# Graph attention, attention mixing and top-two expert feed-forward over node features

A Trainium2 kernel in raw Bass, and a series of changes to it. Each change is traced through the code, then its result is given.

The kernel bins edges by source window of 128 nodes, scattering records to a DRAM list from Pool, and then walks the list in groups of `GE` = 512 edges with gathered table rows and a running-maximum softmax. Sync loads and stores, Pool stages, scatters and gathers, Scalar evaluates exponentials, square roots and GELU, Tensor transposes and multiplies into eight PSUM banks, and Vector does most of the remaining arithmetic. The node features stay in `xs` through the graph step, the attention mixing and a router with expert feed-forward layers, handled in windows and in batches of `NB` windows. Every engine runs its own queue, and order between them comes only from semaphores that count completed instructions or DMAs. Some counters are seeded by memsets into `none` and `started`, so that the first trips of the pipelined loops find their waits met.

## The inputs

The reference program's inputs, by name, type and shape:

~~~text
x: float32 [6250, 256]
src: int32 [100000]
dst: int32 [100000]
L0_gnn_W_w: float32 [256, 256]
L0_gnn_W_b: float32 [256]
L0_gnn_a_w: float32 [512]
L0_gnn_a_b: float32 [1]
L0_mix_Wq: float32 [256, 256]
L0_mix_Wkv: float32 [512, 256]
L0_mix_Wproj: float32 [256, 256]
L0_mix_bproj: float32 [256]
L0_ffn_router_w: float32 [8, 256]
L0_ffn_w1: float32 [8, 256, 256]
L0_ffn_b1: float32 [8, 256]
L0_ffn_w2: float32 [8, 256, 256]
L0_ffn_b2: float32 [8, 256]
~~~

## The kernel

This version passes the check below. Parts that the changes do not touch are left out, as marked.

~~~python
from contextlib import ExitStack
import concourse.bass as bass
from concourse import mybir
F32 = mybir.dt.float32
I32 = mybir.dt.int32
U16 = mybir.dt.uint16
BF16 = mybir.dt.bfloat16
F16 = mybir.dt.float16
ALU = mybir.AluOpType
ACT = mybir.ActivationFunctionType
AX = mybir.AxisListType
P = 128
ds = bass.ds
def graph_layer(nc, x, src, dst, W_w, W_b, a_w, a_b, Wq, Wkv, Wproj, bproj, router_w, w1, b1, w2, b2, out):
    N, D = x.shape
    E = src.shape[0]
    X = router_w.shape[0]
    H = 8
    DH = D // H
    ALPHA = 0.2
    W = -(-N // P)
    LAST = N - (W - 1) * P
    EC = -(-E // P)
    EFULL = E // EC
    EREST = E - EFULL * EC
    assert EFULL == P - 1 and EREST > 0
    FROM = P - 32
    GT = 4
    GE = GT * P
    GR = 6
    NG = (E + (GE - 1) * W + W - 1) // GE
    NGL = (NG - GR) // GR
    T = NG * GT
    TP = T + -(-EC // P)
    SC = 32
    SH = SC // 2
    FIRST = 4 * SC
    U7 = max(u for u in range(1, 8) if W % u == 0)
    TW = D + 2
    MG = NG
    NB = 4
    FULL = (W - 1) // NB
    REST = W - FULL * NB
    NB = 4
    FULL = (W - 1) // NB
    REST = W - FULL * NB
    SV = 2
    table = nc.dram_tensor("table", [W * P, TW], F32).ap()
    binned = nc.dram_tensor("binned", [P * TP, 2], I32).ap()
    with ExitStack() as ctx:
        def sb(name, shape, dt=F32):
            return ctx.enter_context(nc.sbuf_tensor(name, shape, dt))
        def sem(name):
            return ctx.enter_context(nc.semaphore(name))
# ... lines 55 to 72 left out
        WE = X * 2 * D
# ... lines 74 to 127 left out
        ntc = sb("ntc", [64, 1])
        ntci = sb("ntci", [64, 1], I32)
        tec = sb("tec", [64, 1])
        tsc = sb("tsc", [64, 1])
        sidx = sb("sidx", [P, 2, SH], I32)
        srec = sb("srec", [P, 2, SH, 2], I32)
        stats7 = sb("stats7", [P, U7, 6])
        agg7 = sb("agg7", [P, U7, 2])
        idle = sb("idle", [P, 1])
        rest = sb("rest", [P, 1])
        carry = sb("carry", [P, 1])
        mv = sb("mv", [P, W, 2])
        sd = sb("sd", [P, W])
# ... lines 141 to 165 left out
        G = part(GR, GT, TW)
        Gh = work[:, 0:GR * GT * TW].bitcast(F16).rearrange("p (r j c) -> p r j c", r=GR, j=GT)
        hot = part(GR, GT, P // 2).bitcast(F16)
        V = part(2, GT, P)
        OT = part(2, GT, P)
# ... lines 171 to 175 left out
        U = part(D + 1)
# ... lines 177 to 190 left out
        w4 = sb("w4", [P, GR, GT])
        w4h = sb("w4h", [P, GR, GT], F16)
        w4l = sb("w4l", [P, GR, GT])
        dn = sb("dn", [P, 1])
        rd = sb("rd", [P, 1])
        x2 = (xn[:, :], wh[:, :])
        x2T = (xnT[:, :, :], prod[:, 0, :].rearrange("p (h c) -> p h c", h=2))
        norms = (0, 2, 3)
        lg, ex, sc, one1, one2 = (lst_f[:, n * W * X:(n + 1) * W * X].rearrange("p (w e) -> p w e", e=X)
                                  for n in range(5))
        comb = slot[:, 0:W * X].bitcast(F32).rearrange("p (w e) -> p w e", e=X)
        from_end = sb("from_end", [P, X])
        started = sb("started", [P, 6])
        none = sb("none", [P, 5])
        top, key, tot, rt = cnt, ntf, tend, base
        bank = [ctx.enter_context(nc.psum_tensor(f"bank{n}", [P, 512], F32)) for n in range(8)]
        loaded = {n: sem("loaded_" + n) for n in ("edges", "neighbours", "x", "raw", "weights", "experts", "list")}
        filled, padded = sem("filled"), sem("padded")
        consts = sem("consts")
        masks = sem("masks")
        blank = sem("blank")
        dv = sem("dv")
        counted, r_mask, r_scan, r_set = sem("counted"), sem("r_mask"), sem("r_scan"), sem("r_set")
        prefix, ntc_done, slot_done = sem("prefix"), sem("ntc_done"), sem("slot_done")
# ... lines 215 to 230 left out
        (e_m4, e_fdp, e_hot, e_V, e_VT, e_ml, e_mx, e_cc, e_R, e_gc, e_gg, e_OT, e_EX, e_s1, e_s2,
         e_s3, e_s4, e_w4, e_w4l, e_Sl, e_S, e_A, e_U) = (sem("e_" + k) for k in (
             "m4", "fdp", "hot", "V", "VT", "ml", "mx", "cc", "R", "gc", "gg", "OT", "EX", "s1", "s2",
             "s3", "s4", "w4", "w4l", "Sl", "S", "A", "U"))
        f_dn, f_rd, f_hh, f_x = (sem("f_" + k) for k in ("dn", "rd", "hh", "x"))
        w_hi, w_lo, b_parts = sem("w_hi"), sem("w_lo"), sem("b_parts")
        m_st, m_ag0, m_ag, m_sd, m_rs, m_x2, m_x1, m_xt, m_xhi, m_xlo, m_lg, m_diff, m_ex, m_comb = (
            sem("m_" + k) for k in ("st", "ag0", "ag", "sd", "rs", "x2", "x1", "xt", "xhi", "xlo", "lg", "diff", "ex",
                                    "comb"))
        m_up, m_gelu, m_hi, m_lo, m_y, m_acc, m_out = (
            sem("m_" + k) for k in ("up", "gelu", "hi", "lo", "y", "acc", "out"))
        binned_p = binned.rearrange("(p t) c -> p t c", t=TP)
        assert MG <= 512
        turned, spreads, sums = (0, 6), (1, 7), (2, 3)
        def row(a, n):
            return a.rearrange("(a n) -> a n", a=1).to_broadcast([n, a.shape[0]])
        block = ctx.enter_context(nc.Block())
        @block.sync
        def _(sp):
            a = FROM
            for n, (arr, buf) in enumerate(((src, srci), (dst, dsti))):
                edges = loaded["edges" if n == 0 else "neighbours"]
                sp.dma_start(buf[0:a, :], arr[0:a * EC].rearrange("(p c) -> p c", c=EC)).then_inc(edges, 16)
                sp.wait_ge(padded, 2)
                sp.dma_start(buf[a:EFULL, :], arr[a * EC:EFULL * EC].rearrange("(p c) -> p c", c=EC)
                             ).then_inc(edges, 16)
                sp.dma_start(buf[EFULL:EFULL + 1, 0:EREST], arr[EFULL * EC:E].rearrange("(p c) -> p c", p=1)
                             ).then_inc(edges, 16)
            sp.wait_ge(filled, 1)
            sp.dma_start(xs[:, 0:W - 1, :], x[0:(W - 1) * P, :].rearrange("(w p) c -> p w c", p=P)
                         ).then_inc(loaded["x"], 16)
            sp.dma_start(xs[0:LAST, W - 1, :], x[(W - 1) * P:N, :]).then_inc(loaded["x"], 16)
            sp.wait_ge(filled, 3)
            sp.dma_start(binned_p, lst[:, :, :]).then_inc(blank, 16)
            sp.dma_start(wraw[:, 0:2, :], Wq.rearrange("(h p) c -> p h c", p=P)).then_inc(loaded["raw"], 16)
            sp.dma_start(wraw[:, 2:6, :], Wkv.rearrange("(h p) c -> p h c", p=P)).then_inc(loaded["raw"], 16)
            sp.dma_start(wraw[:, 6:8, :], Wproj.rearrange("(h p) c -> p h c", p=P)).then_inc(loaded["raw"], 16)
            sp.dma_start(rws, router_w).then_inc(loaded["raw"], 16)
            sp.dma_start(b1r, b1).then_inc(loaded["raw"], 16)
            sp.dma_start(wws[:, :, :], W_w.rearrange("(h p) c -> p h c", p=P)).then_inc(loaded["weights"], 16)
            sp.dma_start(wbb[:, :], row(W_b, P)).then_inc(loaded["weights"], 16)
            sp.dma_start(adst[:, :], row(a_w[0:D], P)).then_inc(loaded["weights"], 16)
            sp.dma_start(asrc[:, :], row(a_w[D:2 * D], P)).then_inc(loaded["weights"], 16)
            sp.dma_start(abb[:, :], row(a_b, P)).then_inc(loaded["weights"], 16)
            sp.dma_start(bpb[:, :], row(bproj, P)).then_inc(loaded["weights"], 16)
            sp.wait_ge(n_fd, 2 * W)
            sp.wait_ge(n_hi, W)
            sp.wait_ge(n_lo, W)
            sp.dma_start(table.rearrange("(w p) c -> p w c", p=P), tab[:, :, :]).then_inc(table_out, 16)
            sp.wait_ge(a_qs, W)
            sp.dma_start(stagew_e, w1.rearrange("e (h p) f -> p e h f", p=P)).then_inc(loaded["experts"], 16)
            sp.wait_ge(w_hi, 1)
            sp.wait_ge(w_lo, 1)
            sp.dma_start(stagew_e, w2.rearrange("e (h p) f -> p e h f", p=P)).then_inc(loaded["experts"], 16)
            sp.wait_ge(w_hi, 2)
            sp.wait_ge(w_lo, 2)
            for n in (0, 32):
                sp.dma_start(stageb[n:n + 1, :], b2.rearrange("(a e) d -> a (e d)", a=1)
                             ).then_inc(loaded["experts"], 16)
            sp.wait_ge(scattered[0], 16 * (SH * (EC // SC) + min(SH, EC % SC)))
            sp.wait_ge(scattered[1], 16 * (SH * (EC // SC) + max(0, EC % SC - SH)))
            sp.dma_start(lst[:, :, :], binned_p).then_inc(loaded["list"], 16)
            def result(i, n):
                rows = ds(i * (NB * P), n * P)
                sp.dma_start(out[rows, :].rearrange("(w p) c -> p w c", p=P), xs[:, ds(i * NB, n), :]
                             ).then_inc(m_out, 16)
            with sp.Fori(0, FULL) as i:
                sp.wait_ge(m_acc, i * (NB * X) + (NB * X + NB))
                result(i, NB)
            sp.wait_ge(m_acc, FULL * NB * X + REST * X + NB)
            if REST > 1:
                result(FULL, REST - 1)
            sp.dma_start(out[(W - 1) * P:N, :], xs[0:LAST, W - 1, :]).then_inc(m_out, 16)
            sp.wait_ge(m_out, 16 * (FULL + min(REST, 2)))
        @block.gpsimd
        def _(pool):
            pool.memset(xs[:, W - 1, :], 0.0).then_inc(filled, 1)
            pool.memset(lst[:, :, 0], 0).then_inc(filled, 1)
            pool.memset(lst[:, :, 1], -1).then_inc(filled, 1)
            pool.iota(posf, pattern=[[1, EC]], base=T * P, channel_multiplier=0,
                      allow_small_or_imprecise_dtypes=True).then_inc(consts, 1)
            pool.iota(iotap[:, :], pattern=[[1, P]], base=0, channel_multiplier=0,
                      allow_small_or_imprecise_dtypes=True).then_inc(consts, 1)
# ... lines 314 to 333 left out
            pool.wait_ge(slot_done, 1)
            pool.wait_ge(blank, 16)
            def stage(c, n, b):
                pool.tensor_copy(sidx[:, b, 0:n], slot[:, c]).then_inc(staged[b], 1)
                pool.tensor_copy(srec[:, b, 0:n, :], rec[:, c, :]).then_inc(staged[b], 1)
            def scatter(b, n):
                pool.tensor_tensor(rest[:, :], iotap[:, 0:1], iotap[:, 0:1], ALU.add)
                for j in range(n):
                    pool.indirect_dma_start(binned, bass.IndirectOffsetOnAxis(ap=sidx[:, b, j:j + 1], axis=0),
                                            srec[:, b, j, :], None).then_inc(scattered[b], 16)
            for b in range(2):
                stage(slice(b * SH, (b + 1) * SH), SH, b)
# ... lines 346 to 356 left out
            for b in range(2):
                n = min(SH, EC - full * SC - b * SH)
                if n > 0:
# ... lines 360 to 362 left out
                    scatter(b, n)
            pool.wait_ge(loaded["list"], 16)
            pool.wait_ge(table_out, 16)
            pool.wait_ge(c_in, 1)
            def gather(g, r):
                if not (isinstance(g, int) and g == 0):
                    pool.wait_ge(carried, g)
                pool.wait_ge(listed, g + 1)
                pool.tensor_tensor(carry[:, :], iotap[:, 0:1], iotap[:, 0:1], ALU.add).then_inc(carried, 1)
                for j in range(GT):
                    pool.indirect_dma_start(G[:, r, j, :], None, table,
                                            bass.IndirectOffsetOnAxis(ap=gidx[:, r, j:j + 1], axis=0)
                                            ).then_inc(rows_in[r], 16)
# ... lines 376 to 386 left out
        def _(act):
# ... lines 388 to 398 left out
            def turned_norm(i):
                act.wait_ge(n_xt, i + 1)
                act.copy(xnT[:, :, :], bank[0][:, 0:D].rearrange("p (h c) -> p h c", h=2)).then_inc(n_xnT, 1)
# ... lines 402 to 426 left out
            def queries(i, waits=True):
                if waits:
                    act.wait_ge(a_num, i)
                act.copy(qs[:, :, :], qT[:, :, ds(i * P, P)]).then_inc(a_qs, 1)
            def attended(i):
                act.wait_ge(a_at, i + 1)
                act.copy(attT[:, :, :], bank[6][:, 0:D].rearrange("p (h c) -> p h c", h=2)).then_inc(a_attT, 1)
            queries(0, False)
            with act.Fori(0, W - 1) as i:
# ... lines 436 to 438 left out
            for n in range(2):
                act.wait_ge(loaded["experts"], 16 * (n + 1))
                act.copy(wparts[2 * n], stagew_e).then_inc(w_hi, 1)
            act.wait_ge(loaded["list"], 16)
            act.copy(meta[:, :, 0:GT], lst[:, 0:MG * GT, 1].rearrange("p (g j) -> p g j", j=GT)).then_inc(meta_sb, 1)
            act.wait_ge(meta_sb, 2)
            def group_data(g, r, c):
                act.copy(m4[:, r, 0:GT + 3], meta[:, c, :]).then_inc(e_m4, 1)
            def one_hot_turned(g):
                act.wait_ge(e_ml, g[0] + 1)
                b = g[1] % 2
                act.activation(OT[:, b, :, :], bank[turned[b]][:, :].rearrange("p (j e) -> p j e", j=GT), ACT.Sign
                               ).then_inc(e_OT, 1)
# ... lines 452 to 460 left out
            def exps(g):
                r = g[1] % GR
                act.wait_ge(e_s4, g[0] + 1)
                act.activation(w4[:, r, :], s4[:, r, :], ACT.Exp)
                act.activation(w4h[:, r, :], s4[:, r, :], ACT.Exp).then_inc(e_w4, 1)
            def weights(g, freed=True):
                r = g[1] % GR
                act.wait_ge(e_w4, g[0] + 1)
                if freed:
                    act.wait_ge(e_A, g[0] - 1)
                for j in range(GT):
                    ins = act.activation(Sp[0][:, r % 2, j, :], hot[:, r, j, :], ACT.Copy,
                                         scale=w4[:, r, j:j + 1])
                ins.then_inc(e_S, 1)
            def change(g):
                r = g[1] % GR
                act.wait_ge(e_gc, g[0] + 1)
                act.activation(gg[:, r:r + 1], gc[:, r:r + 1], ACT.Exp, bias=m4[:, r, GT + 1:GT + 2]
                               ).then_inc(e_gg, 1)
            def neighbours(r, c):
                act.copy(gidx[:, r, :], lst[:, c, 0]).then_inc(listed, 1)
            def step(g, r, k, first=False, left=NG):
                if left > 3:
                    values((g + 3, r + 3), k)
                if left > 2:
                    one_hot_turned((g + 2, r + 2))
                if not (first and r < -1) and left > 1:
                    exps((g + 1, r + 1))
                if left > 2:
                    change((g + 2, r + 2))
                if not (first and r < 0):
                    if left > GR:
                        neighbours(r, slice((g + GR) * GT, (g + GR + 1) * GT) if first or left < NG else
                                   ds(g * GT + GR * GT, GT))
                    if left > 4:
                        group_data(g + 4, (r + 4) % GR, slice(g + 4, g + 5) if first or left < NG else ds(g + 4, 1))
                if not (first and r < -1) and left > 1:
                    weights((g + 1, r + 1), not (first and r < 1))
# ... lines 499 to 504 left out
                step(r, r, 16 * GT * (1 + (r + 3) // GR), True)
            with act.Fori(1, NGL) as i:
                for r in range(GR):
                    step(i * GR + r, r, i * (16 * GT) + 16 * GT * (1 + (r + 3) // GR))
            for g in range(NGL * GR, NG):
                step(g, g % GR, 16 * GT * (1 + (g + 3) // GR), left=NG - g)
            act.wait_ge(m_ag, W // U7)
            act.activation(sd[:, :], mv[:, :, 1], ACT.Sqrt, bias=epsc[:, :]).then_inc(m_sd, 1)
            with act.Fori(0, W // U7) as i:
                for u in range(U7):
                    w = i * U7 + u
                    act.wait_ge(m_xt, w + 2)
                    act.wait_ge(m_xlo, w + (0 if u > 1 else 1))
                    act.wait_ge(m_lg, w + (0 if u > 1 else 1))
                    x2t = bank[norms[u % 3]][:, 0:D].rearrange("p (h c) -> p h c", h=2)
                    act.copy(x2p[0][:, :, ds(w * P, P)], x2t)
                    act.copy(x2T[u % 2], x2t).then_inc(m_xhi, 1)
            act.wait_ge(m_diff, 1)
            act.activation(ex, lg, ACT.Exp).then_inc(m_ex, 1)
            act.wait_ge(b_parts, 1)
            def hidden(k, b, e, n):
                act.wait_ge(m_up, k + 1)
                act.wait_ge(m_lo, k + 1)
                for f in range(2):
                    act.activation(hT[:, f, 0:n * P], bank[4 + 2 * b + f][:, 0:n * P], ACT.Gelu,
                                   bias=b1c[:, f, e:e + 1]).then_inc(m_gelu, 1)
                act.wait_ge(m_gelu, k * 2 + 6)
                act.copy(hTp[0][:, b, :, 0:n * P], hT[:, :, 0:n * P]).then_inc(m_hi, 1)
            with act.Fori(0, FULL) as i:
                for e in range(X):
                    act.wait_ge(m_y, i * (NB * X) + (NB * e + NB))
                    hidden(i * X + e, e % 2, e, NB)
            for e in range(X):
                act.wait_ge(m_y, 2 * NB + FULL * NB * X + (REST * (e - 1) if e else -NB))
                hidden(FULL * X + e, e % 2, e, REST)
        @block.tensor
        def _(pe):
            pe.wait_ge(consts, 12)
            pe.wait_ge(loaded["raw"], 16 * 5)
            for n in range(8):
                for h in range(2):
# ... lines 546 to 552 left out
            pe.wait_ge(wt_sb, 10)
            pe.wait_ge(counted, W)
            pe.matmul(bank[7][:, 0:W], before[:, :], cnt[:, :], start=True, stop=True)
            pe.matmul(bank[7][:, 64:64 + W], onesf[:, :], cnt[:, :], start=True, stop=True)
            pe.matmul(bank[7][0:W, 128:129], cnt[:, :], onesf[:, 0:1], start=True, stop=True).then_inc(prefix, 1)
            pe.wait_ge(ntc_done, 1)
            pe.matmul(bank[6][0:W, 0:1], before[0:W, 0:W], ntc[0:W, :], start=True, stop=True).then_inc(prefix, 1)
            pe.wait_ge(loaded["weights"], 16 * 6)
            for h in range(2):
                pe.matmul(bank[4 + h][:, 0:D + 1], kk[:, 0:P], wkvT[:, 0, 0:D + 1], start=True, stop=True)
            def turn_norm(i):
                pe.wait_ge(n_xn, i + 1)
                for h in range(2):
                    mm = pe.transpose(bank[0][:, h * P:(h + 1) * P], xn[:, h * P:(h + 1) * P], ident[:, :])
                mm.then_inc(n_xt, 1)
# ... lines 568 to 602 left out
            def numerators(i):
                pe.wait_ge(a_qs, i + 1)
                for h in range(2):
                    mm = pe.matmul(bank[5][:, 0:D + H], qs[:, h, :], bd[:, h, :], start=(h == 0), stop=(h == 1))
                mm.then_inc(a_num, 1)
# ... lines 608 to 626 left out
            def turn(g, r):
                b = r % 2
                pe.wait_ge(e_V, g + 1)
                for j in range(GT):
                    mm = pe.transpose(bank[turned[b]][:, j * P:(j + 1) * P], V[:, b, j, :], ident[:, :])
                mm.then_inc(e_VT, 1)
            def spread(g, r):
                pe.wait_ge(e_OT, g + 1)
                pe.wait_ge(e_R, g + 1)
                pe.wait_ge(e_m4, g + 1)
                for j in range(GT):
                    mm = pe.matmul(bank[spreads[r % 2]][:, 2 * j:2 * j + 2], OT[:, r % 2, j, :], pr[:, r % GR, :],
                                   start=True, stop=True)
                mm.then_inc(e_EX, 1)
# ... lines 641 to 654 left out
            def step(g, r, first=False, left=NG):
                if not (first and r < 0):
                    total(g, r, first)
                if left > 3:
                    turn(g + 3, r + 3)
                if left > 2:
                    spread(g + 2, r + 2)
# ... lines 662 to 670 left out
            with pe.Fori(0, W // U7) as i:
                for u in range(U7 + 1):
                    w = i * U7 + u
                    if u < U7:
                        pe.wait_ge(m_x2, w + 1)
                        pe.wait_ge(m_xhi, w + (-1 if u > 2 else 1))
                        for h in range(2):
                            mm = pe.transpose(bank[norms[u % 3]][:, h * P:(h + 1) * P],
                                              x2[u % 2][:, h * P:(h + 1) * P], ident[:, :])
                        mm.then_inc(m_xt, 1)
                    if u:
                        pe.wait_ge(m_xhi, w + 1)
                        for h in range(2):
                            mm = pe.matmul(bank[1][:, ds((w - 1) * X, X)], x2T[(u - 1) % 2][:, h, :], rwT[:, h, :],
                                           start=(h == 0), stop=(h == 1))
                        mm.then_inc(m_lg, 1)
            PAIRS = ((0, 0), (0, 1), (1, 0))
            def up(k, b, e, i, n):
                pe.wait_ge(m_gelu, k * 2 + 2)
                for f in range(2):
# ... lines 691 to 696 left out
            def down(k, y, b, e, n):
                pe.wait_ge(m_lo, k + 2)
                for j in range(n):
                    pe.wait_ge(m_acc, y + (NB - (n if e else NB) + j + 1))
                    pe.matmul(bank[j][:, 0:D], onesh, b2p[:, e * D:(e + 1) * D], start=True, stop=False)
                    for f in range(2):
# ... lines 703 to 706 left out
            def batch(i, n, after):
                for e in range(X):
                    if e + 1 < X:
                        up(i * X + (e + 1), (e + 1) % 2, e + 1, i, n)
                    elif after:
                        up(i * X + (e + 1), (e + 1) % 2, 0, i + 1, after)
                    down(i * X + e, i * (NB * X) + n * e, e % 2, e, n)
            pe.wait_ge(b_parts, 1)
            pe.wait_ge(m_xlo, W + 1)
            up(0, 0, 0, 0, NB)
            with pe.Fori(0, FULL - 1) as i:
# ... lines 718 to 721 left out
        def _(dve):
            steps = [0]
            def link(ins):
                steps[0] += 1
                ins.then_inc(dv, 1)
                dve.wait_ge(dv, steps[0])
            def pause():
                dve.memset(idle[:, :], 0.0)
            dve.memset(srci[FROM:P, EREST:EC], (W + 1) * P).then_inc(padded, 1)
            dve.memset(dsti[FROM:P, EREST:EC], 0).then_inc(padded, 1)
            dve.wait_ge(loaded["edges"], 16 * 3)
            dve.wait_ge(consts, 5)
            link(dve.tensor_scalar(slot[:, :], srci, 7, None, ALU.logical_shift_right))
            link(dve.tensor_copy(winb, slot[:, :]))
            with dve.Fori(0, W // U7) as i:
                for u in range(U7):
                    if u:
                        dve.wait_ge(counted, i * U7 + u)
                    dve.tensor_scalar(maskb[:, 0, :], winb, iotap[:, ds(i * U7 + u, 1)], None, ALU.is_equal, ALU.add,
                                      accum_out=cnt[:, ds(i * U7 + u, 1)]).then_inc(counted, 1)
                dve.wait_ge(counted, i * U7 + U7)
            dve.wait_ge(blank, 16)
            dve.wait_ge(loaded["neighbours"], 16 * 3)
            link(dve.tensor_scalar(rec[:, :, 1], srci, P - 1, None, ALU.bitwise_and))
            link(dve.tensor_copy(rec[:, :, 0], dsti))
            dve.wait_ge(prefix, 1)
            link(dve.tensor_scalar(nti[:, :], bank[7][:, 64:64 + W], float(GE - 1), None, ALU.add))
            link(dve.tensor_scalar(nti[:, :], nti[:, :], GE.bit_length() - 1, None, ALU.logical_shift_right))
            link(dve.tensor_scalar(ntf[:, :], nti[:, :], 1.0, None, ALU.max))
            link(dve.tensor_scalar(ntci[0:W, :], bank[7][0:W, 128:129], float(GE - 1), None, ALU.add))
            link(dve.tensor_scalar(ntci[0:W, :], ntci[0:W, :], GE.bit_length() - 1, None, ALU.logical_shift_right))
            dve.tensor_scalar(ntc[0:W, :], ntci[0:W, :], 1.0, None, ALU.max).then_inc(ntc_done, 1)
            dve.wait_ge(ntc_done, 1)
            link(dve.tensor_tensor_scan(tend[:, :], onesf[:, 0:W], ntf[:, :], 0.0, ALU.mult, ALU.add))
# ... lines 756 to 763 left out
                def mask(w, b):
                    dve.tensor_scalar(maskb[:, b, cols], winb[:, cols], iotap[:, ds(w, 1)], None, ALU.is_equal
                                      ).then_inc(r_mask, 1)
# ... lines 767 to 795 left out
            link(dve.tensor_copy(inw[0:W, :], stw[0:W, :]))
            dve.wait_ge(loaded["x"], 32)
            with dve.Fori(0, W // U7) as i:
                for u in range(U7):
# ... lines 800 to 803 left out
                for u in range(U7):
                    dve.bn_aggr(agg7[:, u, :], stats7[:, u, :]).then_inc(stat3, 1)
                dve.wait_ge(stat3, i * U7 + U7)
                pause()
                dve.tensor_copy(mv[:, ds(i * U7, U7), :], agg7[:, :, :]).then_inc(stat2, 1)
                dve.wait_ge(stat2, i + 1)
            dve.wait_ge(std_done, 1)
            dve.reciprocal(rs[:, :], sd[:, :]).then_inc(rstd_done, 1)
            dve.wait_ge(rstd_done, 1)
            link(dve.memset(tabh[:, :, D:D + 1], 1.0))
            link(dve.memset(tabh[:, :, D + 1:D + 2], 0.0))
            dve.wait_ge(loaded["weights"], 16 * 6)
            def normed(i):
                dve.tensor_scalar(xn[:, :], xs[:, ds(i, 1), :].rearrange("p a c -> p (a c)"), mv[:, ds(i, 1), 0],
                                  rs[:, ds(i, 1)], ALU.subtract, ALU.mult).then_inc(n_xn, 1)
            def node(i, more=True):
                dve.wait_ge(n_wh, i + 1)
# ... lines 821 to 863 left out
            def attention(i):
                dve.wait_ge(a_num, i + 1)
                dve.tensor_scalar(dmx[:, :], bank[5][:, D:D + H], 1e-6, None, ALU.max).then_inc(a_dm, 1)
                dve.wait_ge(a_dm, i + 1)
                dve.reciprocal(dinv[:, :], dmx[:, :]).then_inc(a_di, 1)
# ... lines 869 to 873 left out
            def add_projection(i):
                x_i = xs[:, ds(i, 1), :].rearrange("p a c -> p (a c)")
                dve.wait_ge(a_pj, i + 1)
                dve.tensor_tensor(mixs, bank[7][:, 0:D], bpb[:, :], ALU.add).then_inc(a_mix, 1)
                dve.wait_ge(a_mix, i + 1)
                dve.tensor_tensor(x_i, x_i, mixs, ALU.add).then_inc(a_x, 1)
                dve.wait_ge(a_x, i + 1)
# ... lines 881 to 885 left out
            for n in range(2):
                dve.wait_ge(loaded["experts"], 16 * (n + 1))
                dve.wait_ge(w_hi, n + 1)
                dve.tensor_tensor(wparts[2 * n + 1], stagew_e, wparts[2 * n], ALU.subtract).then_inc(w_lo, 1)
            dve.wait_ge(loaded["experts"], 16 * 4)
            link(dve.memset(b2p, 0.0))
            link(dve.tensor_copy(b2p[0:1, :], stageb[0:1, :]))
# ... lines 893 to 903 left out
            def one_hot(g, r, j):
                ins = dve.tensor_scalar(hot[:, r, j, :], iotab[:, :], m4[:, r, j:j + 1], None, ALU.is_equal)
                if j == GT - 1:
                    ins.then_inc(e_hot, 1)
            def largest(g, r):
                dve.wait_ge(e_VT, g + 1)
                dve.tensor_reduce(mloc[:, r:r + 1], bank[turned[r % 2]][:, :], AX.X, ALU.max).then_inc(e_ml, 1)
            def running(g, r):
                dve.wait_ge(e_ml, g + 1)
                dve.scalar_tensor_tensor(mx[:, r:r + 1], mx[:, (r - 1) % GR:(r - 1) % GR + 1],
                                         m4[:, r, GT:GT + 1], mloc[:, r:r + 1], ALU.mult, ALU.max
                                         ).then_inc(e_mx, 1)
            def top_score(g, r):
                dve.wait_ge(e_mx, g + 1)
                dve.scalar_tensor_tensor(cc[:, r:r + 1], mx[:, r:r + 1], coff[:, :], pr[:, r, 0:1],
                                         ALU.subtract, ALU.add).then_inc(e_cc, 1)
            def shift(g, r):
                dve.wait_ge(e_cc, g + 1)
                dve.scalar_tensor_tensor(pr[:, r, 1:2], cc[:, r:r + 1], ALPHA, cc[:, r:r + 1], ALU.mult, ALU.max
                                         ).then_inc(e_R, 1)
            def shift_change(g, r):
                dve.wait_ge(e_R, g + 1)
                dve.tensor_scalar(gc[:, r:r + 1], pr[:, (r - 1) % GR, 1:2], pr[:, r, 1:2], 0.0, ALU.subtract, ALU.min
                                  ).then_inc(e_gc, 1)
            def window_end(g):
                with dve.If(dve.snap(last_group) == g + 1):
                    w = dve.snap(window, min_val=0, max_val=W - 1)
                    dve.wait_ge(e_U, g + 1)
                    dve.tensor_scalar(dn[:, :], U[:, D:D + 1], 1e-30, None, ALU.max).then_inc(f_dn, 1)
                    dve.wait_ge(f_dn, w + 1)
                    dve.reciprocal(rd[:, :], dn[:, :]).then_inc(f_rd, 1)
                    dve.wait_ge(f_rd, w + 1)
                    dve.tensor_scalar(hh, U[:, 0:D], rd[:, :], 0.0, ALU.mult, ALU.max).then_inc(f_hh, 1)
                    dve.wait_ge(f_hh, w + 1)
                    x_w = xs[:, ds(w, 1), :].rearrange("p a c -> p (a c)")
                    dve.tensor_tensor(x_w, x_w, hh, ALU.add).then_inc(f_x, 1)
                    dve.wait_ge(f_x, w + 1)
                    pause()
                    dve.reg_load(last_group, tendi[0:1, ds(w + 1, 1)])
                    dve.reg_add(window, window, 1)
            def add_up(g, r, first=False):
                if not first:
                    dve.wait_ge(e_U, g)
                dve.wait_ge(e_gg, g + 1)
                dve.wait_ge(e_A, g + 1)
                dve.scalar_tensor_tensor(U, U, gg[:, r:r + 1], bank[2 + r % 2][:, 0:D + 1], ALU.mult, ALU.add
                                         ).then_inc(e_U, 1)
            def spread_of(r):
                return bank[spreads[r % 2]][:, 0:2 * GT].rearrange("p (j c) -> p j c", c=2)
            def edge_sum(g, r):
                dve.wait_ge(e_EX, g + 1)
                dve.tensor_tensor(s1[:, r, :], spread_of(r)[:, :, 0], G[:, r, :, D + 1], ALU.add).then_inc(e_s1, 1)
            def edge_score(g, r):
                dve.wait_ge(e_s1, g + 1)
                dve.scalar_tensor_tensor(s2[:, r, :], s1[:, r, :], ALPHA, s1[:, r, :], ALU.mult, ALU.max
                                         ).then_inc(e_s2, 1)
            def less_shift(g, r):
                dve.wait_ge(e_s2, g + 1)
                dve.tensor_tensor(s3[:, r, :], s2[:, r, :], spread_of(r)[:, :, 1], ALU.subtract).then_inc(e_s3, 1)
            def bounded(g, r):
                dve.wait_ge(e_s3, g + 1)
                dve.tensor_scalar(s4[:, r, :], s3[:, r, :], 0.0, None, ALU.min).then_inc(e_s4, 1)
            def second_part(g, r):
                dve.wait_ge(e_w4, g + 1)
                dve.tensor_tensor(w4l[:, r, :], w4[:, r, :], w4h[:, r, :], ALU.subtract).then_inc(e_w4l, 1)
            def weights(g, r, freed):
                dve.wait_ge(e_w4l, g + 1)
                if freed:
                    dve.wait_ge(e_A, g - 1)
                for j in range(GT):
                    ins = dve.tensor_scalar(Sp[1][:, r % 2, j, :], hot[:, r, j, :], w4l[:, r, j:j + 1], None,
                                            ALU.mult)
                ins.then_inc(e_Sl, 1)
            def step(g, r, first=False, left=NG):
                n, nr, s, sr, o, orr = g + 1, (r + 1) % GR, g + 2, (r + 2) % GR, g + 3, (r + 3) % GR
                scored = not (first and r < -1) and left > 1
                shifted = left > 2
                added = not (first and r < 1)
                if left > 3:
                    dve.wait_ge(e_m4, o + 1)
                    if not (first and r < 3):
                        dve.wait_ge(e_S, o - 5)
                        dve.wait_ge(e_Sl, o - 5)
                    for j in range(GT):
                        one_hot(o, orr, j)
                shift_steps = [largest, running, top_score, shift, shift_change] if shifted else []
                score_steps = [edge_sum, edge_score, less_shift, bounded] if scored else []
                for m in range(5):
                    if m < len(shift_steps):
                        shift_steps[m](s, sr)
                    if m < len(score_steps):
                        score_steps[m](n, nr)
                if added:
                    add_up(g - 1, (r - 1) % GR, first and r == 1)
                if scored:
                    second_part(n, nr)
                    weights(n, nr, added)
                if added:
                    window_end(g - 1)
# ... lines 1003 to 1008 left out
                for r in range(GR):
                    step(i * GR + r, r)
            for g in range(NGL * GR, NG):
                step(g, g % GR, left=NG - g)
            add_up(NG - 1, (NG - 1) % GR)
            window_end(NG - 1)
            with dve.Fori(0, W // U7) as i:
                for u in range(U7):
                    dve.bn_stats(stats7[:, u, :], xs[:, ds(i * U7 + u, 1), :].rearrange("p a c -> p (a c)")
                                 ).then_inc(m_st, 1)
                dve.wait_ge(m_st, i * U7 + U7)
                pause()
                for u in range(U7):
                    dve.bn_aggr(agg7[:, u, :], stats7[:, u, :]).then_inc(m_ag0, 1)
                dve.wait_ge(m_ag0, i * U7 + U7)
                pause()
                dve.tensor_copy(mv[:, ds(i * U7, U7), :], agg7[:, :, :]).then_inc(m_ag, 1)
                dve.wait_ge(m_ag, i + 1)
            dve.wait_ge(m_sd, 1)
            dve.reciprocal(rs[:, :], sd[:, :]).then_inc(m_rs, 1)
            dve.wait_ge(m_rs, 1)
            def norm(w, u):
                x_i = xs[:, ds(w, 1), :].rearrange("p a c -> p (a c)")
                dve.wait_ge(m_xt, w + (0 if u > 1 else 1))
                dve.wait_ge(m_x1, w + (0 if u > 1 else 1))
                dve.tensor_scalar(x2[u % 2], x_i, mv[:, ds(w, 1), 0], rs[:, ds(w, 1)], ALU.subtract, ALU.mult
                                  ).then_inc(m_x2, 1)
            def norm_lo(w, u):
                cols = ds(w * P, P)
                dve.wait_ge(m_xhi, w + 2)
                dve.tensor_tensor(x2p[1][:, :, cols], x2T[u % 2], x2p[0][:, :, cols], ALU.subtract
                                  ).then_inc(m_xlo, 1)
            def norm_add(w, u):
                x_i = xs[:, ds(w, 1), :].rearrange("p a c -> p (a c)")
                dve.wait_ge(m_x2, w + 1)
                dve.tensor_tensor(x_i, x_i, x2[u % 2], ALU.add).then_inc(m_x1, 1)
            for n, m in enumerate((m_xt, m_x1, m_xlo, m_lg, m_xhi)):
                dve.memset(none[:, n:n + 1], 0.0).then_inc(m, 1)
            with dve.Fori(0, W // U7) as i:
                for u in range(U7 + 1):
                    w = i * U7 + u
                    if u < U7:
                        norm(w, u)
                    if u:
                        norm_lo(w - 1, u - 1)
                    if u < U7:
                        norm_add(w, u)
            dve.memset(started[:, 1:2], 0.0).then_inc(m_lo, 1)
            dve.memset(started[:, 2:3], 0.0).then_inc(m_gelu, 4)
            dve.memset(started[:, 3:4], 0.0).then_inc(m_y, 2 * NB)
            dve.memset(started[:, 4:5], 0.0).then_inc(m_acc, NB)
            def wide(a):
                return a[:, :].rearrange("p (w a) -> p w a", a=1).to_broadcast([P, W, X])
            keys = from_end[:, :].rearrange("p (a e) -> p a e", a=1).to_broadcast([P, W, X])
            dve.wait_ge(m_lg, W + 1)
            link(dve.tensor_copy(lg, bank[1][:, 0:W * X].rearrange("p (w e) -> p w e", e=X)))
            link(dve.tensor_reduce(top[:, :], lg, AX.X, ALU.max))
            dve.tensor_tensor(lg, lg, wide(top), ALU.subtract).then_inc(m_diff, 1)
            dve.wait_ge(m_diff, 1)
            def largest_of(v, one, value):
                link(dve.tensor_tensor(one, v, value, ALU.is_equal))
                link(dve.tensor_tensor(one, one, keys, ALU.mult))
                link(dve.tensor_reduce(key[:, :], one, AX.X, ALU.max))
                link(dve.tensor_tensor(one, keys, wide(key), ALU.is_equal))
            link(dve.memset(top[:, :], 0.0))
            largest_of(lg, one1, wide(top))
            link(dve.scalar_tensor_tensor(sc, one1, -3e38, lg, ALU.mult, ALU.add))
            link(dve.tensor_reduce(top[:, :], sc, AX.X, ALU.max))
            largest_of(sc, one2, wide(top))
            link(dve.tensor_tensor(one1, one1, one2, ALU.add))
            dve.wait_ge(m_ex, 1)
            link(dve.tensor_reduce(tot[:, :], ex, AX.X, ALU.add))
            link(dve.reciprocal(rt[:, :], tot[:, :]))
            link(dve.tensor_tensor(ex, ex, wide(rt), ALU.mult))
            link(dve.tensor_tensor(sc, ex, one1, ALU.mult))
            link(dve.tensor_reduce(tot[:, :], sc, AX.X, ALU.add))
            link(dve.tensor_scalar(tot[:, :], tot[:, :], 1e-12, None, ALU.max))
            link(dve.reciprocal(rt[:, :], tot[:, :]))
            link(dve.tensor_tensor(comb, sc, wide(rt), ALU.mult))
            def split(k, b, n):
                dve.wait_ge(m_hi, k + 1)
                dve.tensor_tensor(hTp[1][:, b, :, 0:n * P], hT[:, :, 0:n * P], hTp[0][:, b, :, 0:n * P],
                                  ALU.subtract).then_inc(m_lo, 1)
            def add(y, i, e, n):
                for j in range(n):
                    dve.wait_ge(m_y, y + (2 * NB + j + 1))
                    dve.wait_ge(m_acc, y + (NB - (n if e else NB) + j + 1))
                    x_w = xs[:, ds(i * NB + j, 1), :].rearrange("p a c -> p (a c)")
                    dve.scalar_tensor_tensor(x_w, bank[j][:, 0:D], comb[:, ds(i * NB + j, 1), e], x_w,
                                             ALU.mult, ALU.add).then_inc(m_acc, 1)
            def batch(i, n, after):
                for e in range(X):
                    if e + 1 < X:
                        split(i * X + (e + 1), (e + 1) % 2, n)
                    elif after:
                        split(i * X + (e + 1), (e + 1) % 2, after)
                    add(i * (NB * X) + n * e, i, e, n)
            dve.wait_ge(m_x1, W + 1)
            split(0, 0, NB)
            with dve.Fori(0, FULL - 1) as i:
                batch(i, NB, NB)
            batch(FULL - 1, NB, REST)
            batch(FULL, REST, 0)
_INS = ['x', 'src', 'dst', 'L0_gnn_W_w', 'L0_gnn_W_b', 'L0_gnn_a_w', 'L0_gnn_a_b', 'L0_mix_Wq', 'L0_mix_Wkv',
        'L0_mix_Wproj', 'L0_mix_bproj', 'L0_ffn_router_w', 'L0_ffn_w1', 'L0_ffn_b1', 'L0_ffn_w2', 'L0_ffn_b2']
def kernel(**inputs):
# ... lines 1115 to 1120 left out
    for name in _INS:
        a = _np.ascontiguousarray(inputs[name])
        arrays[f"in_{name}_dram"] = a
        args.append(nc.dram_tensor(f"in_{name}_dram", a.shape, _mybir.dt.from_np(a.dtype), kind="ExternalInput").ap())
    shape = inputs['x'].shape
    args.append(nc.dram_tensor("out_dram", shape, _mybir.dt.float32, kind="ExternalOutput").ap())
# ... lines 1127 to 1129 left out
~~~

## The check

Each version is built for the chip and then run in the instruction-level simulator with its race detector on. The run must end, and the outputs must be finite and agree with the reference within bounds. A version can fail by a data race (a PSUM bank conflict among them), a semaphore race, a deadlock, NaN or inf, wrong values, a read of memory that it has not written, or a refusal by the build. The simulator fills memory that was never written with NaN and refuses most reads of bytes that still belong to an earlier tile.

## Change 1, to the kernel above

This one passes the check and is taken as given; a later change starts from it.

~~~diff
--- before.py
+++ after.py
@@ -32,9 +32,9 @@
     NGL = (NG - GR) // GR
     T = NG * GT
     TP = T + -(-EC // P)
-    SC = 32
+    SC = 64
     SH = SC // 2
-    FIRST = 4 * SC
+    FIRST = 2 * SC
     U7 = max(u for u in range(1, 8) if W % u == 0)
     TW = D + 2
     MG = NG
@@ -194,7 +194,7 @@
         dn = sb("dn", [P, 1])
         rd = sb("rd", [P, 1])
         x2 = (xn[:, :], wh[:, :])
-        x2T = (xnT[:, :, :], prod[:, 0, :].rearrange("p (h c) -> p h c", h=2))
+        x2T = [xnT[:, :, :]] + [prod[:, n, :].rearrange("p (h c) -> p h c", h=2) for n in range(2)]
         norms = (0, 2, 3)
         lg, ex, sc, one1, one2 = (lst_f[:, n * W * X:(n + 1) * W * X].rearrange("p (w e) -> p w e", e=X)
                                   for n in range(5))
@@ -514,11 +514,12 @@
                 for u in range(U7):
                     w = i * U7 + u
                     act.wait_ge(m_xt, w + 2)
-                    act.wait_ge(m_xlo, w + (0 if u > 1 else 1))
-                    act.wait_ge(m_lg, w + (0 if u > 1 else 1))
+                    if u == 0 or u > 2:
+                        act.wait_ge(m_xlo, w + (-1 if u else 1))
+                        act.wait_ge(m_lg, w + (-1 if u else 1))
                     x2t = bank[norms[u % 3]][:, 0:D].rearrange("p (h c) -> p h c", h=2)
                     act.copy(x2p[0][:, :, ds(w * P, P)], x2t)
-                    act.copy(x2T[u % 2], x2t).then_inc(m_xhi, 1)
+                    act.copy(x2T[u % 3], x2t).then_inc(m_xhi, 1)
             act.wait_ge(m_diff, 1)
             act.activation(ex, lg, ACT.Exp).then_inc(m_ex, 1)
             act.wait_ge(b_parts, 1)
@@ -681,7 +682,7 @@
                     if u:
                         pe.wait_ge(m_xhi, w + 1)
                         for h in range(2):
-                            mm = pe.matmul(bank[1][:, ds((w - 1) * X, X)], x2T[(u - 1) % 2][:, h, :], rwT[:, h, :],
+                            mm = pe.matmul(bank[1][:, ds((w - 1) * X, X)], x2T[(u - 1) % 3][:, h, :], rwT[:, h, :],
                                            start=(h == 0), stop=(h == 1))
                         mm.then_inc(m_lg, 1)
             PAIRS = ((0, 0), (0, 1), (1, 0))
@@ -735,9 +736,9 @@
             link(dve.tensor_copy(winb, slot[:, :]))
             with dve.Fori(0, W // U7) as i:
                 for u in range(U7):
-                    if u:
-                        dve.wait_ge(counted, i * U7 + u)
-                    dve.tensor_scalar(maskb[:, 0, :], winb, iotap[:, ds(i * U7 + u, 1)], None, ALU.is_equal, ALU.add,
+                    if u > 1:
+                        dve.wait_ge(counted, i * U7 + (u - 1))
+                    dve.tensor_scalar(maskb[:, u % 2, :], winb, iotap[:, ds(i * U7 + u, 1)], None, ALU.is_equal, ALU.add,
                                       accum_out=cnt[:, ds(i * U7 + u, 1)]).then_inc(counted, 1)
                 dve.wait_ge(counted, i * U7 + U7)
             dve.wait_ge(blank, 16)
@@ -1036,7 +1037,7 @@
             def norm_lo(w, u):
                 cols = ds(w * P, P)
                 dve.wait_ge(m_xhi, w + 2)
-                dve.tensor_tensor(x2p[1][:, :, cols], x2T[u % 2], x2p[0][:, :, cols], ALU.subtract
+                dve.tensor_tensor(x2p[1][:, :, cols], x2T[u % 3], x2p[0][:, :, cols], ALU.subtract
                                   ).then_inc(m_xlo, 1)
             def norm_add(w, u):
                 x_i = xs[:, ds(w, 1), :].rearrange("p a c -> p (a c)")
@@ -1045,12 +1046,12 @@
             for n, m in enumerate((m_xt, m_x1, m_xlo, m_lg, m_xhi)):
                 dve.memset(none[:, n:n + 1], 0.0).then_inc(m, 1)
             with dve.Fori(0, W // U7) as i:
-                for u in range(U7 + 1):
+                for u in range(U7 + 2):
                     w = i * U7 + u
                     if u < U7:
                         norm(w, u)
-                    if u:
-                        norm_lo(w - 1, u - 1)
+                    if u > 1:
+                        norm_lo(w - 2, u - 2)
                     if u < U7:
                         norm_add(w, u)
             dve.memset(started[:, 1:2], 0.0).then_inc(m_lo, 1)
@@ -1076,6 +1077,11 @@
             link(dve.tensor_reduce(top[:, :], sc, AX.X, ALU.max))
             largest_of(sc, one2, wide(top))
             link(dve.tensor_tensor(one1, one1, one2, ALU.add))
+            def split(k, b, n):
+                dve.wait_ge(m_hi, k + 1)
+                dve.tensor_tensor(hTp[1][:, b, :, 0:n * P], hT[:, :, 0:n * P], hTp[0][:, b, :, 0:n * P],
+                                  ALU.subtract).then_inc(m_lo, 1)
+            split(0, 0, NB)
             dve.wait_ge(m_ex, 1)
             link(dve.tensor_reduce(tot[:, :], ex, AX.X, ALU.add))
             link(dve.reciprocal(rt[:, :], tot[:, :]))
@@ -1085,10 +1091,6 @@
             link(dve.tensor_scalar(tot[:, :], tot[:, :], 1e-12, None, ALU.max))
             link(dve.reciprocal(rt[:, :], tot[:, :]))
             link(dve.tensor_tensor(comb, sc, wide(rt), ALU.mult))
-            def split(k, b, n):
-                dve.wait_ge(m_hi, k + 1)
-                dve.tensor_tensor(hTp[1][:, b, :, 0:n * P], hT[:, :, 0:n * P], hTp[0][:, b, :, 0:n * P],
-                                  ALU.subtract).then_inc(m_lo, 1)
             def add(y, i, e, n):
                 for j in range(n):
                     dve.wait_ge(m_y, y + (2 * NB + j + 1))
@@ -1104,7 +1106,6 @@
                         split(i * X + (e + 1), (e + 1) % 2, after)
                     add(i * (NB * X) + n * e, i, e, n)
             dve.wait_ge(m_x1, W + 1)
-            split(0, 0, NB)
             with dve.Fori(0, FULL - 1) as i:
                 batch(i, NB, NB)
             batch(FULL - 1, NB, REST)
~~~

## Change 2, on top of change 1

~~~diff
--- before.py
+++ after.py
@@ -131,6 +131,7 @@
         tsc = sb("tsc", [64, 1])
         sidx = sb("sidx", [P, 2, SH], I32)
         srec = sb("srec", [P, 2, SH, 2], I32)
+        wstats = sb("wstats", [P, W, 6])
         stats7 = sb("stats7", [P, U7, 6])
         agg7 = sb("agg7", [P, U7, 2])
         idle = sb("idle", [P, 1])
@@ -234,8 +235,8 @@
              "s3", "s4", "w4", "w4l", "Sl", "S", "A", "U"))
         f_dn, f_rd, f_hh, f_x = (sem("f_" + k) for k in ("dn", "rd", "hh", "x"))
         w_hi, w_lo, b_parts = sem("w_hi"), sem("w_lo"), sem("b_parts")
-        m_st, m_ag0, m_ag, m_sd, m_rs, m_x2, m_x1, m_xt, m_xhi, m_xlo, m_lg, m_diff, m_ex, m_comb = (
-            sem("m_" + k) for k in ("st", "ag0", "ag", "sd", "rs", "x2", "x1", "xt", "xhi", "xlo", "lg", "diff", "ex",
+        m_st, m_ag, m_sd, m_rs, m_x2, m_x1, m_xt, m_xhi, m_xlo, m_lg, m_diff, m_ex, m_comb = (
+            sem("m_" + k) for k in ("st", "ag", "sd", "rs", "x2", "x1", "xt", "xhi", "xlo", "lg", "diff", "ex",
                                     "comb"))
         m_up, m_gelu, m_hi, m_lo, m_y, m_acc, m_out = (
             sem("m_" + k) for k in ("up", "gelu", "hi", "lo", "y", "acc", "out"))
@@ -508,7 +509,7 @@
                     step(i * GR + r, r, i * (16 * GT) + 16 * GT * (1 + (r + 3) // GR))
             for g in range(NGL * GR, NG):
                 step(g, g % GR, 16 * GT * (1 + (g + 3) // GR), left=NG - g)
-            act.wait_ge(m_ag, W // U7)
+            act.wait_ge(m_ag, W)
             act.activation(sd[:, :], mv[:, :, 1], ACT.Sqrt, bias=epsc[:, :]).then_inc(m_sd, 1)
             with act.Fori(0, W // U7) as i:
                 for u in range(U7):
@@ -940,6 +941,9 @@
                     dve.tensor_tensor(x_w, x_w, hh, ALU.add).then_inc(f_x, 1)
                     dve.wait_ge(f_x, w + 1)
                     pause()
+                    dve.bn_stats(wstats[:, ds(w, 1), :].rearrange("p a c -> p (a c)"), x_w).then_inc(m_st, 1)
+                    dve.wait_ge(m_st, w + 1)
+                    pause()
                     dve.reg_load(last_group, tendi[0:1, ds(w + 1, 1)])
                     dve.reg_add(window, window, 1)
             def add_up(g, r, first=False):
@@ -1013,18 +1017,9 @@
                 step(g, g % GR, left=NG - g)
             add_up(NG - 1, (NG - 1) % GR)
             window_end(NG - 1)
-            with dve.Fori(0, W // U7) as i:
-                for u in range(U7):
-                    dve.bn_stats(stats7[:, u, :], xs[:, ds(i * U7 + u, 1), :].rearrange("p a c -> p (a c)")
-                                 ).then_inc(m_st, 1)
-                dve.wait_ge(m_st, i * U7 + U7)
-                pause()
-                for u in range(U7):
-                    dve.bn_aggr(agg7[:, u, :], stats7[:, u, :]).then_inc(m_ag0, 1)
-                dve.wait_ge(m_ag0, i * U7 + U7)
-                pause()
-                dve.tensor_copy(mv[:, ds(i * U7, U7), :], agg7[:, :, :]).then_inc(m_ag, 1)
-                dve.wait_ge(m_ag, i + 1)
+            dve.wait_ge(m_st, W)
+            for w in range(W):
+                dve.bn_aggr(mv[:, w, :], wstats[:, w, :]).then_inc(m_ag, 1)
             dve.wait_ge(m_sd, 1)
             dve.reciprocal(rs[:, :], sd[:, :]).then_inc(m_rs, 1)
             dve.wait_ge(m_rs, 1)
~~~

The change computes `bn_stats` per window inside `window_end` into a new `wstats`, and replaces the later statistics loop with `W` `bn_aggr` instructions written straight into `mv`. Two things are to be checked: whether `window_end` takes its branch exactly once per window so `m_st` reaches `W` with every `wstats` slice final, and whether `m_ag` at `W` proves all of `mv` written before the `Sqrt`.

`ntf` is raised to at least 1.0 and `tend` is its running sum, so each window ends at least one group after the one before. `window_end` is called for every group from 0 to `NG - 1`, and `NG` leaves room for a partly filled group per window. A taken branch advances `window` by 1 and loads the next end, so W branches give `m_st` W increments. Inside, `bn_stats` follows `dve.wait_ge(f_x, w + 1)`, which proves `hh` added into `x_w`, and that window is next written in `norm_add`. Each branch fills its own slice of `wstats`. `dve.wait_ge(m_st, W)` needs all W increments, so every slice is final before the first `bn_aggr` reads one.

`m_ag` now gets its only increments from the W unrolled `bn_aggr`, one each, into the separate slices `mv[:, w, :]`. The count W is reached only when every one has completed, so `mv[:, :, 1]` is whole when Scalar starts the `Sqrt`. `norm` reads `mv` only behind `m_sd`, which that `Sqrt` raises.

Verdict: it passes the check.

Result: the version passed the check.

## Change 3, on top of change 2

~~~diff
--- before.py
+++ after.py
@@ -942,7 +942,6 @@
                     dve.wait_ge(f_x, w + 1)
                     pause()
                     dve.bn_stats(wstats[:, ds(w, 1), :].rearrange("p a c -> p (a c)"), x_w).then_inc(m_st, 1)
-                    dve.wait_ge(m_st, w + 1)
                     pause()
                     dve.reg_load(last_group, tendi[0:1, ds(w + 1, 1)])
                     dve.reg_add(window, window, 1)
~~~

The change removes the wait on `m_st` that follows `bn_stats` inside `window_end`, keeping the second `pause()` and the later wait for `W`. Two things are to be checked: whether the remaining `m_st` wait proves every `wstats` slice written before `bn_aggr` reads it, and whether nothing rewrites `x_w` or disturbs the `window` address of a `bn_stats` still in flight.

Each `bn_stats` adds 1 to `m_st`, and W branches make W. `dve.wait_ge(m_st, W)` ahead of the `bn_aggr` instructions still needs all of them, so every `wstats` slice is proven written. `x_w` is next written by `norm_add`, behind that wait, and `w` was snapped before `dve.reg_add(window, window, 1)`. Both places hold.

What the removed line also ordered is `idle`. Each `pause()` is `dve.memset(idle[:, :], 0.0)` and increments nothing. The first follows `dve.wait_ge(f_x, w + 1)`, which proves work only up to the addition. In the version it starts from, the wait on `m_st` stood before the second; `bn_stats` sits behind the first memset in Vector's FIFO queue, so its increment showed that memset finished. Now only `bn_stats`, on other buffers, lies between the two, with no wait.

The second write of `idle` is unordered against the first, and the race detector refuses it. Both write 0.0 and no printed line reads `idle`, so their order changes no value.

Verdict: it fails with a data race.

Result: the version failed with a data race.

~~~text
RaceCondition: Single-core race (core 0)
WRITE(idle) without proper synchronization with prior op WRITE(idle) which is DVE instruction #1560, but this WRITE is only synchronized with DVE instructions through #1559.
Prior Instruction I-5349 : DVE Memset wait:S[f_x]>=R[DVE_tmp_5334] out=[dt.float32@idle_set:[[1, 128], [1, 1]]] mode=Const constant=0 
Current Instruction I-5357 : DVE Memset out=[dt.float32@idle_set:[[1, 128], [1, 1]]] mode=Const constant=0 
~~~

## Change 4, on top of change 2

~~~diff
--- before.py
+++ after.py
@@ -1072,11 +1072,6 @@
             link(dve.tensor_reduce(top[:, :], sc, AX.X, ALU.max))
             largest_of(sc, one2, wide(top))
             link(dve.tensor_tensor(one1, one1, one2, ALU.add))
-            def split(k, b, n):
-                dve.wait_ge(m_hi, k + 1)
-                dve.tensor_tensor(hTp[1][:, b, :, 0:n * P], hT[:, :, 0:n * P], hTp[0][:, b, :, 0:n * P],
-                                  ALU.subtract).then_inc(m_lo, 1)
-            split(0, 0, NB)
             dve.wait_ge(m_ex, 1)
             link(dve.tensor_reduce(tot[:, :], ex, AX.X, ALU.add))
             link(dve.reciprocal(rt[:, :], tot[:, :]))
@@ -1086,6 +1081,10 @@
             link(dve.tensor_scalar(tot[:, :], tot[:, :], 1e-12, None, ALU.max))
             link(dve.reciprocal(rt[:, :], tot[:, :]))
             link(dve.tensor_tensor(comb, sc, wide(rt), ALU.mult))
+            def split(k, b, n):
+                dve.wait_ge(m_hi, k + 1)
+                dve.tensor_tensor(hTp[1][:, b, :, 0:n * P], hT[:, :, 0:n * P], hTp[0][:, b, :, 0:n * P],
+                                  ALU.subtract).then_inc(m_lo, 1)
             def add(y, i, e, n):
                 for j in range(n):
                     dve.wait_ge(m_y, y + (2 * NB + j + 1))
@@ -1100,7 +1099,8 @@
                     elif after:
                         split(i * X + (e + 1), (e + 1) % 2, after)
                     add(i * (NB * X) + n * e, i, e, n)
-            dve.wait_ge(m_x1, W + 1)
+            dve.wait_ge(m_x1, W)
+            split(0, 0, NB)
             with dve.Fori(0, FULL - 1) as i:
                 batch(i, NB, NB)
             batch(FULL - 1, NB, REST)
~~~

The change moves `split` and its first call back behind the `comb` computation and lowers the wait on `m_x1` before it from `W + 1` to `W`. Two things are to be checked: whether the last `norm_add` into `xs` is proven finished before `add` touches the same rows, and whether no engine needs the `m_lo` increment of `split(0, 0, NB)` before the Vector queue reaches it.

`m_x1` starts at 1 and each `norm_add` adds 1, so it ends at W+1. A wait for W leaves the last `norm_add` unproven by that line. Behind it on Vector come the routing instructions, and each `link` waits on `dv` for its own instruction. The Trainium skill's "PSUM — Partial Sum Buffer" calls Vector's queue strict FIFO and has engine-attached increments fire on completion. The linked write of `comb` sits behind `norm_add` of window W-1, so its increment covers that write to `xs` before any `add`.

The split takes `m_lo` from 1 to 2, which the first `down` on Tensor and the second `hidden` on Scalar need. In the stretch moved ahead of it, Vector waits for `m_ex`, `dv` and `m_x1`, then for `m_hi` in the split itself. `m_ex` comes from `ex`, ahead of every `hidden` on Scalar. `m_hi` comes from the first `hidden`, which asks `m_lo` for the 1 seeded through `started` and `m_up` for Tensor's first `up`, issued before any `down`. None needs the moved increment.

Verdict: it passes the check.

Result: the version passed the check.
